# A change to a kernel

A Trainium2 kernel in raw Bass. Each change is traced through the code before it is run; then its result is given, and at the end why.

## The inputs

From the reference program:

~~~python
kernel_name = 'mk_gnn_resnorm_d2_gnn_r8_2baa54'
~~~

The reference program's inputs, by name, type and shape:

~~~text
x: float32 [12500, 128]
src: int32 [412500]
dst: int32 [412500]
edge_attr_4: float32 [412500, 4]
edge_attr_64: float32 [412500, 64]
node_vec1: float32 [12500, 1]
L0_gnn_W1: float32 [128, 128]
L0_gnn_b1: float32 [128]
L0_gnn_W2: float32 [128, 128]
L0_gnn_b2: float32 [128]
L1_gnn_W_sc0: float32 [32, 32]
L1_gnn_W_sc1: float32 [32, 32]
L1_gnn_W_l1_0: float32 [32, 32]
L1_gnn_W_l1_1: float32 [32, 32]
L1_gnn_W_fc1: float32 [64, 64]
L1_gnn_W_fc2: float32 [64, 128]
L1_gnn_W_l2_A0: float32 [32, 32]
L1_gnn_W_l2_B0: float32 [32, 32]
L1_gnn_W_l2_C1: float32 [32, 32]
L1_gnn_W_l2_D1: float32 [32, 32]
L1_gnn_W_l3_A: float32 [32, 1]
L1_gnn_W_l3_B: float32 [32, 1]
~~~

## The kernel

This version passes the check below. Parts that the changes do not touch are left out, as marked.

~~~python
from contextlib import ExitStack
import numpy as np
import concourse.bass as bass
from concourse import mybir
from concourse.alu_op_type import AluOpType as ALU
ACT = mybir.ActivationFunctionType
AX = mybir.AxisListType
F32 = mybir.dt.float32
BF16 = mybir.dt.bfloat16
I32 = mybir.dt.int32
I16 = mybir.dt.int16
F16 = mybir.dt.float16
U8 = mybir.dt.uint8
F32R = mybir.dt.float32r
P = 128
# ... lines 16 to 18 left out
MUL = 32
# ... lines 20 to 22 left out
T = 8
GE = P * T
NG = -(-E // GE)
SLOTS = 8
FAR = 1 << 14
TC = -(-NG // P)
QB = 4
WIDE = P // 2
LAST = (NB + 1) * P - WIDE
# ... lines 32 to 48 left out
UNIT = 4
UNITS_OF = P // UNIT
UBANKS = 2
URING = 3
# ... lines 53 to 58 left out
SPAN = 2 * BLK
# ... lines 60 to 64 left out
USLOTS = 3
# ... lines 66 to 94 left out
def staged_steps(engine, stages, slots=2):
# ... lines 96 to 116 left out
def later(g, n):
    return not isinstance(g, int) or g >= n
# ... lines 119 to 125 left out
        self.engine, self.c = engine, c
# ... lines 127 to 135 left out
class Constants:
    def __init__(self, nc, ctx, c, w):
        self.c, self.w, self.n_loads = c, w, 0
        def sb(name, shape, dt=F32):
            return ctx.enter_context(nc.sbuf_tensor(name, shape, dt))
# ... lines 141 to 159 left out
        self.cleared = sem("weights_cleared")
        self.made = sem("masks_made")
    def make_iotas(self, pool):
        pool.iota(self.iota_i[:], [[1, P]], base=0, channel_multiplier=0).then_inc(self.iotas, 1)
        pool.iota(self.col_i[:], [[1, 1]], base=0, channel_multiplier=1).then_inc(self.iotas, 1)
        pool.iota(self.vec_i[:], [[1, 3], [3, MUL]], base=MUL, channel_multiplier=-1).then_inc(self.iotas, 1)
        pool.iota(self.quad_i[:], [[-MUL, 4]], base=0, channel_multiplier=1).then_inc(self.iotas, 1)
    def load(self, sp):
# ... lines 168 to 187 left out
        sp.wait_ge(self.cleared, 1)
        load(self.l3[0:MUL, 0:1], w["L1_gnn_W_l3_A"])
        load(self.l3[0:MUL, 1:2], w["L1_gnn_W_l3_B"])
        for i in range(2):
            half = slice(ES * i, ES * (i + 1))
            load(c.w_fc1[half, half], w["L1_gnn_W_fc1"])
            for to, at in enumerate((0, 2, 1, 3)):
                load(c.w_fc2[half, P * i + MUL * to:P * i + MUL * (to + 1)],
                     w["L1_gnn_W_fc2"][:, MUL * at:MUL * (at + 1)])
    def make_masks(self, dve):
# ... lines 198 to 200 left out
        dve.memset(c.w_fc2[:], 0.0).then_inc(self.cleared, 1)
        dve.memset(c.one_row[:], 1.0)
        dve.wait_ge(self.iotas, 4)
        dve.tensor_copy(c.iota[:], self.iota_i[:]).then_inc(self.made, 1)
# ... lines 205 to 208 left out
        dve.tensor_scalar(c.ident[:], c.iota[:], self.col[:, 0:1], None, ALU.is_equal)
        dve.tensor_reduce(self.vec_mask[:], self.vec_hit[:], AX.X, ALU.add).then_inc(self.made, 1)
# ... lines 211 to 233 left out
class BoundsTable:
    def __init__(self, nc, ctx, c, dst_groups, bounds_dram, base_dram):
        self.nc = nc
        self.c, self.dst_groups, self.bounds_dram, self.base_dram = c, dst_groups, bounds_dram, base_dram
        def sb(name, shape, dt=F32):
            return ctx.enter_context(nc.sbuf_tensor(name, shape, dt))
# ... lines 240 to 247 left out
        self.base = sb("bt_base", [P, TC])
# ... lines 249 to 255 left out
    def store(self, sp):
        c = self.c
        sp.wait_ge(self.step, 6)
        with self.nc.allow_non_contiguous_dma(reason="a table of a few numbers per partition"):
            sp.dma_start(self.bounds_dram.rearrange("(c p) e -> p c e", p=P), self.bounds[:]).then_inc(self.moved, 16)
            sp.dma_start(self.base_dram.rearrange("(c p) -> p c", p=P), self.base[:]).then_inc(self.moved, 16)
        sp.wait_ge(self.moved, 32)
        sp.dma_start(c.bounds[:], self.bounds_dram.rearrange("(a g) e -> a (g e)", a=1)).then_inc(self.moved, 16)
        sp.dma_start(c.base[:], self.base_dram.partition_broadcast(P)).then_inc(self.moved, 16)
        sp.wait_ge(self.moved, 64)
    def work_out(self, dve):
# ... lines 267 to 277 left out
        dve.tensor_copy(self.base[:], self.least[:]).then_inc(self.step, 1)
        dve.wait_ge(self.step, 3)
        dve.tensor_scalar(self.bounds[:, :, 1], self.most_in[:], 1.0, None, ALU.add).then_inc(self.step, 1)
def find_rows(nc, c, w, coarse, fine, dst_groups, node_vec, bounds_dram, base_dram, row_i, own):
    ctx = ExitStack()
    with ctx:
# ... lines 284 to 289 left out
        def sb(n, shape, dt=F32):
            return ctx.enter_context(nc.sbuf_tensor("w_" + n, shape, dt))
# ... lines 292 to 311 left out
        with nc.Block() as block:
# ... lines 313 to 324 left out
            def _(pool):
                pool.iota(first_i[:], [[OWN, WP]], base=0, channel_multiplier=0).then_inc(iotas, 1)
                pool.iota(own_i[:], [[OWN * P, JG], [1, OWN]], base=0, channel_multiplier=OWN).then_inc(iotas, 1)
# ... lines 328 to 335 left out
            def _(dve):
# ... lines 337 to 356 left out
                for k in range(OWN):
                    last = dve.tensor_tensor(
                        near_lt[:, :, k, :], near_f[:],
                        own[:].rearrange("p (j k) -> p j k", k=OWN)[:, :, k:k + 1].to_broadcast([P, JG, FINE]),
# ... lines 361 to 363 left out
                dve.tensor_reduce(near[:], near_lt[:], AX.X, ALU.add).then_inc(made, 1)
                dve.wait_ge(made, 5)
                dve.tensor_tensor(row_i[:].rearrange("p (j k) -> p j k", k=OWN), near[:],
                                  quad_f[:, :, None].to_broadcast([P, JG, OWN]), ALU.add).then_inc(rows_ready, 1)
# ... lines 368 to 382 left out
def count_edges(nc, c, pairs_of_edges, row_i, own, degree_dram, a_dram):
    ctx = ExitStack()
    with ctx:
        def sb(n, shape, dt=F32):
            return ctx.enter_context(nc.sbuf_tensor("a_" + n, shape, dt))
# ... lines 388 to 413 left out
        sums = [ctx.enter_context(nc.psum_tensor(f"a_sums{i}", [P, UNIT, 256], F32)) for i in range(URING)]
        over_d = ctx.enter_context(nc.psum_tensor("a_over_d", [P, 512], F32))
        turned = ctx.enter_context(nc.psum_tensor("a_turned", [P, 2, 2 * P], F32))
# ... lines 417 to 423 left out
        LINKS = 2
        with nc.Block() as block:
            @block.gpsimd
            def _(pool):
                pool.iota(key_i[:], [[1, KEYS]], base=0, channel_multiplier=0).then_inc(iotas, 1)
                pool.iota(shift_i[:], [[1, 1]], base=-SLOT, channel_multiplier=1).then_inc(iotas, 1)
# ... lines 430 to 455 left out
            def _(dve):
                dve.memset(ones[:], 1.0)
                dve.tensor_copy(lo_tab[:], c.iota[:])
# ... lines 459 to 463 left out
                dve.tensor_scalar(shift[:], upper[:], float(HI), float(MISS), ALU.mult, ALU.add).then_inc(tables, 1)
                dve.wait_ge(tables, 3)
                def split_pair(m):
# ... lines 467 to 473 left out
                    dve.tensor_tensor(hit[:, b], of[:, :, :, 1],
                                      own[:, 2 * m:2 * m + 2, None].to_broadcast([P, 2, SLOT]), ALU.is_equal
                                      ).then_inc(taken, 1)
                    dve.wait_ge(chain, m * LINKS + 1)
                    dve.tensor_copy(lo[:, b], lo_i[:, b]).then_inc(chain, 1)
                    dve.wait_ge(taken, m + 1)
                    dve.scalar_tensor_tensor(key[:, b], hit[:, b], float(-MISS), hi_i[:, b], ALU.mult, ALU.add
                                             ).then_inc(split, 1)
                    dve.tensor_reduce(degree[:, 2 * m:2 * m + 2], hit[:, b], AX.X, ALU.add).then_inc(degree_ready, 1)
                def make_hot(n):
# ... lines 484 to 487 left out
                    for hot, tab, of, cols in ((lo_hot, lo_tab, lo_pair, P), (key_hot, key_tab, key_pair, KEYS)):
                        halves = [P, BATCH, cols // 2, 2]
                        last = dve.tensor_tensor(
                            hot[:, n % 2].rearrange("p s (l k) -> p s l k", k=2),
                            tab[:].rearrange("p (l k) -> p l k", k=2)[:, None].to_broadcast(halves),
                            of[:, m % 3, here, None, :].to_broadcast(halves), ALU.is_equal)
# ... lines 494 to 503 left out
                dve.tensor_reduce(total[:], degree[:], AX.X, ALU.add).then_inc(total_ready, 1)
                dve.wait_ge(all_ready, 1)
                dve.tensor_scalar(c.ok[:], turned[:, 0, 0:1], float(E), None, ALU.is_equal).then_inc(made, 1)
                dve.wait_ge(made, 1)
                dve.tensor_scalar(c.ok_far[:], c.ok[:], float(4 * FAR), None, ALU.mult)
                dve.tensor_scalar(slow[:], c.ok[:], float(1 - NG), float(NG), ALU.mult, ALU.add).then_inc(made, 1)
# ... lines 510 to 512 left out
                dve.tensor_reduce(c.out_degree[:], over_d[:, 0:HI * UNIT].rearrange("p (h d) -> p h d", d=UNIT),
                                  AX.X, ALU.add)
            @block.tensor
            def _(pe):
                def turn(m):
                    pe.wait_ge(chain, (m + 1) * LINKS)
# ... lines 519 to 521 left out
                    pe.transpose(turned[:, 0, 0:P], lo[:, m % 2].rearrange("p h e -> p (h e)"), c.ident[:])
                    pe.transpose(turned[:, 1, 0:P], key[:, m % 2].rearrange("p h e -> p (h e)"), c.ident[:]
# ... lines 524 to 535 left out
                for u in range(ALL):
# ... lines 537 to 541 left out
                    for i in range(UNIT):
                        n = u * UNIT + i
                        mm = pe.matmul(sums[u % URING][:, i, 0:KEYS], lo_hot[:, n // BATCH % 2, n % BATCH],
# ... lines 545 to 554 left out
                pe.matmul(turned[:, 0, 0:1], ones[:], total[:], start=True, stop=True).then_inc(all_ready, 1)
            @block.scalar
            def _(act):
                def keep(m):
# ... lines 559 to 561 left out
                    act.activation(lo_pair[:, m % 3], turned[:, 0, 0:P, None].to_broadcast([P, P, 2]), ACT.Copy)
                    act.activation(key_pair[:, m % 3], turned[:, 1, 0:P, None].to_broadcast([P, P, 2]), ACT.Identity,
# ... lines 564 to 567 left out
                for u in range(ALL):
# ... lines 569 to 573 left out
                    act.activation(
                        a_sb[:, m % 2].rearrange("p h (g d) -> p h g d", g=2)[:, :, :, at * UNIT:(at + 1) * UNIT],
                        sums[u % URING][:, :, 0:KEYS].rearrange("p d (g h) -> p h g d", g=2), ACT.Copy
# ... lines 577 to 579 left out
def norm_degrees(nc, c, edges, degree_dram):
    ctx = ExitStack()
    with ctx:
        def sb(n, shape, dt=F32):
            return ctx.enter_context(nc.sbuf_tensor("s_" + n, shape, dt))
        def sem(n):
            return ctx.enter_context(nc.semaphore("s_" + n))
# ... lines 587 to 599 left out
        turned = ctx.enter_context(nc.psum_tensor("s_turned", [P, 512], F32))
# ... lines 601 to 603 left out
        LINKS = 3
# ... lines 605 to 608 left out
        with nc.Block() as block:
# ... lines 610 to 620 left out
            def _(dve):
                dve.tensor_scalar(degree[:, 0], c.out_degree[:], c.ok[:, 0:1], None, ALU.mult)
                dve.wait_ge(turned_ready, 1)
                dve.tensor_scalar(degree[:, 1], turned[:, 0:NB], c.ok[:, 0:1], None, ALU.mult).then_inc(done, 1)
                dve.wait_ge(done, 1)
                dve.sem_inc(group_past, 1)
                with groups(dve, "dve") as g:
# ... lines 628 to 632 left out
                    dve.wait_ge(chain, dve.snap(g * LINKS + 1))
                    dve.tensor_scalar(hi[:].rearrange("p k t -> p (k t)"), hi_i[:], c.ok_far[:, 0:1], None, ALU.add
                                      ).then_inc(chain, 1)
                    dve.tensor_copy(lo[:].rearrange("p k t -> p (k t)"), lo_i[:])
                    dve.wait_ge(chain, dve.snap(g * LINKS + 2))
                    dve.tensor_tensor(hi[:], hi[:], far[:, None, :].to_broadcast([P, 2, T]), ALU.add).then_inc(chain, 1)
                    dve.wait_ge(chain, dve.snap(g * LINKS + 3))
                    for k in range(2):
                        dve.tensor_tensor(hot_lo[:, k], c.iota[:, None, 0:P].to_broadcast([P, T, P]),
                                          lo[:, k, :, None].to_broadcast([P, T, P]), ALU.is_equal)
                        last = dve.tensor_tensor(hot_hi[:, k], c.iota[:, None, 0:HI].to_broadcast([P, T, HI]),
                                                 hi[:, k, :, None].to_broadcast([P, T, HI]), ALU.is_equal)
                    last.then_inc(hot_ready, 1)
                    dve.wait_ge(counts_ready, dve.snap(g + 1))
                    dve.tensor_tensor(degree[:], degree[:], counts[:, :, 0:HI], ALU.add).then_inc(group_past, 1)
# ... lines 648 to 655 left out
            def _(pe):
                pe.wait_ge(landed, 16)
                pe.transpose(turned[:, 0:NB], rows[:], c.ident[0:NB, 0:NB]).then_inc(turned_ready, 1)
# ... lines 659 to 669 left out
def convolve_counts(nc, c, name, table, a_dram, acc, scaled=None):
    ctx = ExitStack()
    with ctx:
        def sb(n, shape, dt=F32):
            return ctx.enter_context(nc.sbuf_tensor(f"{name}_{n}", shape, dt))
        def sem(n):
            return ctx.enter_context(nc.semaphore(f"{name}_{n}"))
# ... lines 677 to 680 left out
        wide = [sb(f"wide_{n}", [P, USLOTS, 2, SPAN], F32R) for n in ("act", "dve")]
        sums = [ctx.enter_context(nc.psum_tensor(f"{name}_sums{i}", [P, SPAN], F32)) for i in range(2)]
# ... lines 683 to 685 left out
        cleared, ready, lead_ready, part0, part1, sums_kept = [
            sem(n) for n in ("cleared", "ready", "lead_ready", "part0", "part1", "sums_kept")]
# ... lines 688 to 702 left out
        def widen(n, unit):
# ... lines 704 to 707 left out
            return (wide[unit % 2][:, slot, 0:h].rearrange("p h (b d) -> p b h d", b=2)[:, 0:k],
                    raw[:, n % ASLOTS, 0:k, h0:h0 + h, :])
        with nc.Block() as block:
            @block.sync
            def _(sp):
                def load_x(i):
# ... lines 714 to 718 left out
                    if i == NHC - 1:
                        sp.wait_ge(cleared, 1)
# ... lines 721 to 740 left out
            def _(act):
                def take_lead(i):
                    slot = i % XSLOTS
                    if scaled is not None:
                        act.wait_ge(ready, i + 1)
                        for p, s, to in rows(scaled, i):
                            act.dma_start(to, x[p, slot, s]).then_inc(kept[slot], 16)
                    act.wait_ge(lead_ready, i + 1)
                    act.activation(parts[:, 0, i * HCH:(i + 1) * HCH], lead[:].bitcast(F32), ACT.Copy
                                   ).then_inc(part0, 1)
                def keep(s):
                    act.wait_ge(dve_used, 2 * (s + 1) * NHC)
                    g, past = 4 * s, 4 * s + 2 * blocks_of(s)
                    while g < past:
# ... lines 755 to 757 left out
                        mul = act.activation(by_own[:, j, k:k + some],
                                             sums[s % 2][:, at:at + some * P].rearrange("p (k q) -> p k q", q=P),
                                             ACT.Copy, scale=c.ok[:, 0:1])
                        g += some
                    mul.then_inc(sums_kept, 1)
                for n in range(NSPAN * NHC):
# ... lines 764 to 766 left out
                    for k in range(2):
# ... lines 768 to 770 left out
                        to, of = widen(n, 2 * k)
                        act.activation(to, of, ACT.Copy).then_inc(act_wide, 1)
# ... lines 773 to 776 left out
            def _(dve):
                dve.memset(flat[:, NB * P:(NB + 1) * P], 0.0)
                def scale(i):
                    slot = i % XSLOTS
                    if i == NHC - 1:
# ... lines 782 to 785 left out
                        dve.memset(x[:, slot, HCH - 1, :], 0.0).then_inc(cleared, 1)
                    dve.wait_ge(x_landed[slot], rows_of_slot(i))
                    if scaled is not None:
                        dve.tensor_tensor(x[:, slot], x[:, slot],
                                          c.dout[:, i * HCH:(i + 1) * HCH, None].to_broadcast([P, HCH, D]), ALU.mult
                                          ).then_inc(ready, 1)
                def take_lead(i):
                    if i == NHC - 1:
                        dve.wait_ge(cleared, 1)
# ... lines 795 to 805 left out
                scale(0)
                for n in range(NSPAN * NHC):
                    if n < NHC:
                        take_lead(n)
                        if n + 1 < NHC:
                            scale(n + 1)
                        take_rest(n)
                    dve.wait_ge(raw_landed[n % ASLOTS], n // ASLOTS * 16 + 16)
                    for k in range(2):
# ... lines 815 to 817 left out
                        to, of = widen(n, 2 * k + 1)
                        dve.tensor_copy(to, of).then_inc(dve_wide, 1)
            @block.tensor
            def _(pe):
                for s in range(NSPAN):
                    if s >= 2:
                        pe.wait_ge(sums_kept, s - 1)
                    for i in range(NHC):
# ... lines 826 to 830 left out
                        for unit, k in enumerate(UNITS):
                            due = 2 * n + unit // 2
                            pe.wait_ge((act_wide, dve_wide)[unit % 2], due + 1)
                            for j in range(k):
                                for part in range(2):
                                    cols = blocks_of(s) * BLK
                                    mm = pe.matmul(sums[s % 2][:, 0:cols], parts[:, part, h],
                                                   wide[unit % 2][:, due % USLOTS, j, 0:cols],
# ... lines 839 to 841 left out
def convolve_rest(nc, c, name, table, edges, acc):
    ctx = ExitStack()
    with ctx:
        def sb(n, shape, dt=F32):
            return ctx.enter_context(nc.sbuf_tensor(f"{name}_{n}", shape, dt))
        def sem(n):
            return ctx.enter_context(nc.semaphore(f"{name}_{n}"))
# ... lines 849 to 852 left out
        hot = sb("hot", [P, T, WIDE])
        flat = acc[:].rearrange("p b n -> p (b n)")
        sums = ctx.enter_context(nc.psum_tensor(f"{name}_sums", [P, 512], F32))
        ends_landed, rows_landed, rel_ready, hot_ready, sums_ready, sums_added, group_past = [
            sem(n) for n in ("ends_landed", "rows_landed", "rel_ready", "hot_ready", "sums_ready", "sums_added",
# ... lines 858 to 862 left out
        with nc.Block() as block:
# ... lines 864 to 869 left out
            def _(pool):
                landed_reg = pool.alloc_register(f"{name}_pool_landed")
                with groups(pool, "pool") as g:
# ... lines 873 to 875 left out
                    for t in range(T):
# ... lines 877 to 879 left out
                        ).then_inc(rows_landed, 16)
            @block.vector
            def _(dve):
# ... lines 883 to 888 left out
                with groups(dve, "dve") as g:
                    dve.wait_ge(ends_landed, dve.snap(g * 16 + 16))
                    dve.tensor_scalar(rel[:], ends[:, T:2 * T], c.base[:, bass.ds(g, 1)], c.ok_far[:, 0:1],
                                      ALU.subtract, ALU.add).then_inc(rel_ready, 1)
                    dve.reg_add(rels, rels, 1)
                    dve.load([first, past], c.bounds[0:1, bass.ds(g * 2, 2)])
                    with dve.Fori(first, past, WIDE) as at:
                        dve.wait_ge(rel_ready, rels)
                        dve.tensor_tensor(hot[:], c.iota[:, None, 0:WIDE].to_broadcast([P, T, WIDE]),
                                          rel[:, :, None].to_broadcast([P, T, WIDE]), ALU.is_equal
# ... lines 899 to 901 left out
                        dve.tensor_scalar(rel[:], rel[:], float(-WIDE), None, ALU.add).then_inc(rel_ready, 1)
                        dve.reg_add(rels, rels, 1)
                        dve.wait_ge(sums_ready, visits)
                        there = bass.ds(dve.snap(at, min_val=0, max_val=LAST), WIDE)
                        dve.tensor_tensor(flat[:, there], flat[:, there], sums[:, 0:WIDE], ALU.add
# ... lines 907 to 910 left out
            def _(pe):
# ... lines 912 to 914 left out
                with groups(pe, "pe") as g:
                    rows_due = pe.snap(g * (16 * T) + 16 * T)
                    pe.load([first, past], c.bounds[0:1, bass.ds(g * 2, 2)])
                    with pe.Fori(first, past, WIDE):
                        pe.wait_ge(rows_landed, rows_due)
                        pe.wait_ge(hot_ready, visits)
                        for t in range(T):
                            mm = pe.matmul(sums[:, 0:WIDE], rows[:, t, :], hot[:, t, :], start=t == 0, stop=t == T - 1)
                        mm.then_inc(sums_ready, 1)
                        pe.reg_add(visits, visits, 1)
def first_nodes(nc, c, acc, table):
    ctx = ExitStack()
    with ctx:
# ... lines 928 to 931 left out
        agg_ready, prod_ready, bias_ready, made = [
            ctx.enter_context(nc.semaphore("n1_" + n)) for n in ("agg_ready", "prod_ready", "bias_ready", "made")]
        stored = [ctx.enter_context(nc.semaphore(f"n1_stored{i}")) for i in range(2)]
        with nc.Block() as block:
            @block.gpsimd
            def _(pool):
                def body(i, b, blocks):
                    if later(i, 2):
                        pool.wait_ge(made, i - 1)
                    k = len(blocks)
                    pool.tensor_tensor(bias[:, b, 0:k], c.b1[:, None, :].to_broadcast([P, k, D]),
                                       c.dout[:, bass.ds(i * QB, k), None].to_broadcast([P, k, D]),
# ... lines 944 to 946 left out
            def _(act):
                def body(i, b, blocks):
                    if later(i, 2):
                        act.wait_ge(prod_ready, i - 1)
                    act.activation(agg[:, b, 0:len(blocks)], acc[:, bass.ds(i * QB, len(blocks)), :],
                                   ACT.Copy).then_inc(agg_ready, 1)
                node_steps(act, body)
            @block.tensor
            def _(pe):
                def body(i, b, blocks):
                    pe.wait_ge(agg_ready, i + 1)
                    if later(i, 2):
# ... lines 959 to 964 left out
            def _(dve):
                def body(i, b, blocks):
                    if later(i, 2):
# ... lines 968 to 970 left out
                    for j, n in enumerate(blocks):
                        last = dve.scalar_tensor_tensor(out[0:n, b, j], prod[b][0:n, j, :],
                                                        c.dinout[0:n, bass.ds(i * QB + j, 1)], bias[0:n, b, j],
                                                        ALU.mult, ALU.add)
# ... lines 975 to 988 left out
class Norm:
    def __init__(self, nc, ctx, name):
        sb = lambda n, shape: ctx.enter_context(nc.sbuf_tensor(name + n, shape, F32))
# ... lines 992 to 1015 left out
    def take_root(self, act, i, b, blocks):
        act.wait_ge(self.var_ready, i + 1)
        if later(i, 2):
# ... lines 1019 to 1030 left out
    def apply_scaled(self, act, y, out, i, b, blocks):
        act.wait_ge(self.shift_ready, i + 1)
        for j, n in enumerate(blocks):
            last = act.activation(out[0:n, j], y[0:n, j], ACT.Identity, bias=self.shift[0:n, b, j:j + 1],
                                  scale=self.rstd[0:n, b, j:j + 1])
# ... lines 1036 to 1042 left out
def second_nodes(nc, c, x, acc, x1_dram, table, skip_dram):
    ctx = ExitStack()
    with ctx:
        def sb(n, shape):
            return ctx.enter_context(nc.sbuf_tensor("n2_" + n, shape, F32))
        def sem(n):
            return ctx.enter_context(nc.semaphore("n2_" + n))
# ... lines 1050 to 1058 left out
        turned = ctx.enter_context(nc.psum_tensor("n2_turned", [P, QB, P], F32))
        both = [ctx.enter_context(nc.psum_tensor(f"n2_both{b}", [P, QB, 2 * D], F32)) for b in range(2)]
# ... lines 1061 to 1067 left out
        with nc.Block() as block:
            @block.sync
            def _(sp):
                def load(i, slot, blocks):
                    if later(i, AHEAD):
# ... lines 1073 to 1091 left out
            def _(act):
                act.wait_ge(s.set_up, 1)
                def stage_sums(i, b, blocks):
                    if later(i, 2):
                        act.wait_ge(prod_ready, i - 1)
                    act.activation(agg[:, b, 0:len(blocks)], acc[:, bass.ds(i * QB, len(blocks)), :], ACT.Copy
                                   ).then_inc(agg_ready, 1)
                def turn(i, b, blocks):
                    act.wait_ge(turned_ready, i + 1)
                    if later(i, 2):
                        act.wait_ge(both_ready, i - 1)
                    act.activation(x1t[:, b, 0:len(blocks)], turned[:, 0:len(blocks)], ACT.Copy
                                   ).then_inc(x1t_ready, 1)
                def scale_features(i, b, blocks):
                    act.wait_ge(both_ready, i + 1)
                    if later(i, 2):
                        act.wait_ge(feat_stored[b], (i - b) * 16)
                    for j, n in enumerate(blocks):
                        last = act.activation(feat[0:n, b, j], both[b][0:n, j, :], ACT.Copy,
                                              scale=c.node_vec[0:n, bass.ds(i * QB + j, 1)])
# ... lines 1112 to 1115 left out
            def _(pe):
                def convolve(i, b, blocks):
                    pe.wait_ge(agg_ready, i + 1)
                    if later(i, 2):
# ... lines 1120 to 1123 left out
                def turn(i, b, blocks):
                    pe.wait_ge(x1_ready, i + 1)
                    if later(i, 1):
                        pe.wait_ge(x1t_ready, i)
                    for j, n in enumerate(blocks):
                        mm = pe.transpose(turned[:, j, 0:n], x1[0:n, b, j], c.ident[0:n, 0:n])
                    mm.then_inc(turned_ready, 1)
                def features(i, b, blocks):
                    pe.wait_ge(x1t_ready, i + 1)
                    if later(i, 2):
# ... lines 1134 to 1140 left out
            def _(pool):
                def add_bias(i, slot, blocks):
# ... lines 1143 to 1147 left out
                    if later(i, 2):
                        pool.wait_ge(y_ready, i - 1)
                    if blocks[-1] == P:
                        last = pool.tensor_tensor(xb[:, b], xin[:, slot], c.b2[:, None, :].to_broadcast([P, QB, D]),
                                                  ALU.add)
                    else:
                        for j, n in enumerate(blocks):
                            last = pool.tensor_tensor(xb[0:n, b, j], xin[0:n, slot, j], c.b2[0:n], ALU.add)
                    last.then_inc(xb_ready, 1)
                staged_steps(pool, [add_bias], AHEAD)
            @block.vector
            def _(dve):
                dve.memset(turned[:], 0.0)
                s.clear(dve)
                def residual(i, b, blocks):
                    dve.wait_ge(xb_ready, i + 1)
                    dve.wait_ge(prod_ready, i + 1)
                    if later(i, 2):
                        dve.wait_ge(x1_ready, i - 1)
                    for j, n in enumerate(blocks):
                        last = dve.scalar_tensor_tensor(y[0:n, b, j], prod[b][0:n, j, :],
                                                        c.din[0:n, bass.ds(i * QB + j, 1)], xb[0:n, b, j],
                                                        ALU.mult, ALU.add)
                    last.then_inc(y_ready, 1)
                    dve.wait_ge(s.set_up, 1)
                    dve.wait_ge(y_ready, i + 1)
                    s.statistics(dve, y[:, b], i, b, blocks)
                def normalise(i, b, blocks):
                    s.invert_root(dve, i, b, blocks)
                    if later(i, 2):
                        dve.wait_ge(turned_ready, i - 1)
                        dve.wait_ge(x1_stored[b], (i - b) * 8)
                    s.apply(dve, y[:, b], x1[:, b], i, b, blocks).then_inc(x1_ready, 1)
                staged_steps(dve, [residual, normalise])
def product_edges(nc, c, table, edges, attr, scalars, acc):
    ctx = ExitStack()
    with ctx:
        def sb(n, shape, dt=F32):
            return ctx.enter_context(nc.sbuf_tensor("t_" + n, shape, dt))
        def ps(n, shape=(P, 512)):
            return ctx.enter_context(nc.psum_tensor("t_" + n, list(shape), F32))
        def sem(n):
            return ctx.enter_context(nc.semaphore("t_" + n))
        ends = sb("ends", [P, SLOTS, 2 * T], I32)
        attrs = sb("attrs", [P, SLOTS, T, 4])
        scal = sb("scal", [P, SLOTS, T * ES])
# ... lines 1194 to 1201 stand in the diff
        msg_bc = sb("msg_bc", [P, 2, T, D])
# ... lines 1203 to 1208 stand in the diff
        loaded = [sem(f"loaded{i}") for i in range(SLOTS)]
        rows_landed = [sem(f"rows_landed{i}") for i in range(SLOTS)]
        groups_past, cleared, rel_ready, hot_ready, sums_ready, sums_added = [
            sem(n) for n in ("groups_past", "cleared", "rel_ready", "hot_ready", "sums_ready", "sums_added")]
        turned_ready, scal_t_ready, layer1_ready, hidden_ready, weight_ready, msg_ready, chain_sem = [
            sem(n) for n in ("turned_ready", "scal_t_ready", "layer1_ready", "hidden_ready", "weight_ready",
                             "msg_ready", "chain")]
        ad_ready = sem("ad_ready")
        with nc.Block() as block:
            @block.sync
            def _(sp):
                past_reg, landed_reg = sp.alloc_register("t_sp_past"), sp.alloc_register("t_sp_landed")
                def body(g, slot, r):
                    at = g * GE if not isinstance(g, int) else min(g * GE, E - GE)
                    if later(g, SLOTS):
                        past = worked_out(sp, past_reg, g - (SLOTS - 1))
                        landed = worked_out(sp, landed_reg, r * (16 * T))
                        sp.wait_ge(turned_ready, past)
                    sp.dma_start(scal[:, slot], scalars[bass.ds(at, GE), :].rearrange("(p t) e -> p (t e)", t=T)
                                 ).then_inc(loaded[slot], 16)
                    if later(g, SLOTS):
                        sp.wait_ge(groups_past, past)
                        sp.wait_ge(rows_landed[slot], landed)
                    sp.dma_start(ends[:, slot, :], edges[bass.ds(g, 1)].rearrange("a p e -> p (a e)")
                                 ).then_inc(loaded[slot], 16)
                    if later(g, SLOTS):
                        sp.wait_ge(msg_ready, past)
                    sp.dma_start(attrs[:, slot].rearrange("p t k -> p (t k)"),
                                 attr[bass.ds(at, GE), :].rearrange("(p t) e -> p (t e)", t=T)
                                 ).then_inc(loaded[slot], 16)
                split_groups(sp, body)
            @block.gpsimd
            def _(pool):
                landed_reg, past_reg = pool.alloc_register("t_pool_landed"), pool.alloc_register("t_pool_past")
                def body(g, slot, r):
                    landed = worked_out(pool, landed_reg, r * 48 + 48)
                    past = worked_out(pool, past_reg, g - (SLOTS - 1))
                    pool.wait_ge(loaded[0], 48)
                    pool.wait_ge(loaded[slot], landed)
                    if later(g, SLOTS):
                        pool.wait_ge(msg_ready, past)
                    for t in range(T):
                        pool.indirect_dma_start(
                            out=rows[:, slot, t, :], out_offset=None, in_=table,
                            in_offset=bass.IndirectOffsetOnAxis(ap=ends[:, slot, t:t + 1], axis=0),
                        ).then_inc(rows_landed[slot], 16)
                split_groups(pool, body)
            @block.scalar
            def _(act):
                def turn(g):
                    act.wait_ge(turned_ready, g + 1)
                    if later(g, 1):
                        act.wait_ge(layer1_ready, g)
                    act.activation(scal_t[:], turned[:], ACT.Copy).then_inc(scal_t_ready, 1)
                def hide(g):
                    act.wait_ge(layer1_ready, g + 1)
                    if later(g, 1):
                        act.wait_ge(weight_ready, g)
                    act.activation(hidden[:], layer1[:], ACT.Silu, scale=0.125).then_inc(hidden_ready, 1)
                def scale_ad(g, slot, r):
                    act.wait_ge(loaded[slot], r * 48 + 48)
# ... lines 1270 to 1279 stand in the diff
                scale_ad(0, 0, 0)
                hide(1)
                def body(g, slot, r):
                    if not isinstance(g, int) or g + 2 < NG:
                        turn(g + 2)
                    if not isinstance(g, int) or g + 1 < NG:
                        scale_ad(g + 1, (slot + 1) % SLOTS, r + (slot + 1) // SLOTS)
                    if not isinstance(g, int) or g + 2 < NG:
                        hide(g + 2)
                split_groups(act, body)
            @block.tensor
            def _(pe):
                visits = pe.alloc_register("t_pe_visits")
                bounds = Bounds(pe, "t_pe_bound", c)
                bounds.load(0, 0)
                side = pe.alloc_register("t_pe_side")
                pe.reg_mov(visits, 1)
                pe.reg_mov(side, 0)
                def turn(g, slot, r):
                    pe.wait_ge(loaded[slot], r * 48 + 48)
                    if later(g, 1):
                        pe.wait_ge(scal_t_ready, g)
                    for j in range(T // 2):
                        mm = pe.transpose(turned[:, j * P:(j + 1) * P], scal[:, slot, j * P:(j + 1) * P],
                                          c.ident[:])
                    mm.then_inc(turned_ready, 1)
                def layer_1(g):
                    pe.wait_ge(scal_t_ready, g + 1)
                    if later(g, 1):
                        pe.wait_ge(hidden_ready, g)
                    pe.matmul(layer1[:], c.w_fc1[:], scal_t[:], start=True, stop=True).then_inc(layer1_ready, 1)
                def layer_2(g, b):
                    pe.wait_ge(hidden_ready, g + 1)
                    if later(g, 2):
                        pe.wait_ge(msg_ready, g - 1)
                    for j in range(T // 2):
                        mm = pe.matmul(weight[b][:, 2 * j:2 * j + 2, :], hidden[:, j * P:(j + 1) * P],
                                       c.w_fc2[:], start=True, stop=True)
                    mm.then_inc(weight_ready, 1)
                turn(0, 0, 0)
                layer_1(0)
                turn(1, 1, 0)
                layer_2(0, 0)
                layer_1(1)
                def body(g, slot, r):
                    first, past = bounds.of(slot)
                    if not isinstance(g, int) or g + 2 < NG:
                        turn(g + 2, (slot + 2) % SLOTS, r + (slot + 2) // SLOTS)
                    if not isinstance(g, int) or g + 1 < NG:
                        layer_2(g + 1, (slot + 1) % 2)
                    bounds.load_next(g, slot)
                    if not isinstance(g, int) or g + 2 < NG:
                        layer_1(g + 2)
                    msg_due = pe.snap(g + 1)
                    with pe.Fori(first, past, WIDE):
                        of = pe.snap(side, min_val=0, max_val=1)
                        pe.wait_ge(msg_ready, msg_due)
                        pe.wait_ge(hot_ready, visits)
                        for t in range(T):
                            pe.matmul(sums[:, of, 0:WIDE], msg_ad[:, slot % 2, t, :], hot[:, of, t, :],
                                      start=t == 0, stop=t == T - 1)
                        for t in range(T):
                            mm = pe.matmul(sums[:, of, WIDE:2 * WIDE], msg_bc[:, slot % 2, t, :], hot[:, of, t, :],
                                           start=t == 0, stop=t == T - 1)
                        mm.then_inc(sums_ready, 1)
                        pe.reg_mod(side, visits, 2)
                        pe.reg_add(visits, visits, 1)
                split_groups(pe, body)
            @block.vector
            def _(dve):
# ... lines 1350 to 1355 stand in the diff
                side = dve.alloc_register("t_dve_side")
                side_before = dve.alloc_register("t_dve_side_before")
                bounds = Bounds(dve, "t_dve_bound", c)
                bounds.load(0, 0)
                dve.reg_mov(visits, 0)
                dve.reg_mov(rels, 0)
                dve.reg_mov(before, LAST)
                dve.reg_mov(side, 0)
                dve.reg_mov(side_before, 1)
                LINKS = 4
                flat = acc[:].rearrange("p k b n -> p k (b n)")
                def add_sums():
                    at = bass.ds(dve.snap(before, min_val=0, max_val=LAST), WIDE)
                    of = dve.snap(side_before, min_val=0, max_val=1)
                    dve.wait_ge(sums_ready, visits)
                    dve.wait_ge(sums_added, visits)
                    dve.tensor_tensor(flat[:, :, at], flat[:, :, at],
                                      sums[:, of, 0:2 * WIDE].rearrange("p (k d) -> p k d", k=2), ALU.add
                                      ).then_inc(sums_added, 1)
                def messages(g, slot, r):
# ... lines 1376 to 1382 stand in the diff
                    wide = [P, T, 3, MUL]
                    dve.wait_ge(loaded[slot], r * 48 + 48)
# ... lines 1385 to 1405 stand in the diff
                def body(g, slot, r):
                    first, past = bounds.of(slot)
                    messages(g, slot, r)
                    dve.wait_ge(loaded[slot], r * 48 + 48)
                    dve.wait_ge(rel_ready, rels)
                    dve.tensor_scalar(rel[:], ends[:, slot, T:2 * T], c.base[:, bass.ds(g, 1)], None,
                                      ALU.subtract).then_inc(rel_ready, 1)
                    dve.reg_add(rels, rels, 1)
# ... lines 1414 to 1420 stand in the diff
                        dve.reg_add(visits, visits, 1)
                        dve.reg_add(rels, rels, 1)
                        dve.reg_mov(before, at)
                        dve.reg_mov(side_before, side)
                        dve.reg_mod(side, visits, 2)
                        dve.wait_ge(hot_ready, visits)
                        dve.tensor_scalar(rel[:], rel[:], float(-WIDE), None, ALU.add).then_inc(rel_ready, 1)
                    dve.sem_inc(groups_past, 1)
                split_groups(dve, body)
                add_sums()
def last_nodes(nc, c, acc_ad, acc_bc, x1_dram, skip_dram, out_dram):
    ctx = ExitStack()
    with ctx:
        def sb(n, shape):
            return ctx.enter_context(nc.sbuf_tensor("n3_" + n, shape, F32))
        def sem(n):
            return ctx.enter_context(nc.semaphore("n3_" + n))
        W = D + 1
        agg = sb("agg", [P, 2, 2, QB, P])
        x1 = sb("x1", [P, AHEAD, QB, D])
        skip = sb("skip", [P, AHEAD, QB, D])
        turned_skip = sb("turned_skip", [P, QB, D])
        mix = sb("mix", [P, 2, QB, D])
        y = sb("y", [P, AHEAD, QB, D])
        out = sb("out", [P, 2, QB, D])
        raw, angle, turns, whole, r1, r2, r3, fold, cos_arg, sin_arg, cos, sin, sin_vec = [
            sb(n, [P, NB]) for n in ("raw", "angle", "turns", "whole", "r1", "r2", "r3", "fold", "cos_arg",
                                     "sin_arg", "cos", "sin", "sin_vec")]
        s = Norm(nc, ctx, "n3_")
        conv = [ctx.enter_context(nc.psum_tensor(f"n3_conv{b}", [P, 2, 512], F32)) for b in range(2)]
        agg_ready, conv_ready, conv_kept, angles, trig_ready, mix_ready, y_ready, out_ready, tail = [
            sem(n) for n in ("agg_ready", "conv_ready", "conv_kept", "angles", "trig_ready", "mix_ready",
                             "y_ready", "out_ready", "tail")]
        skip_turned = sem("skip_turned")
        s.semaphores(sem)
        landed = [sem(f"landed{i}") for i in range(AHEAD)]
        stored = [sem(f"stored{i}") for i in range(2)]
        with nc.Block() as block:
            @block.sync
            def _(sp):
                def load(i, slot, blocks):
                    if later(i, AHEAD):
# ... lines 1463 to 1475 left out
            def _(act):
                def stage_sums(i, b, blocks):
                    k = len(blocks)
                    if later(i, 2):
                        act.wait_ge(conv_ready, i - 1)
                    act.activation(agg[:, b, 0, 0:k], acc_ad[:, bass.ds(i * QB, k), :], ACT.Copy)
                    act.activation(agg[:, b, 1, 0:k], acc_bc[:, bass.ds(i * QB, k), :], ACT.Copy
# ... lines 1483 to 1488 left out
                def normalise(i, slot, blocks):
                    b = slot % 2
                    if later(i, 2):
# ... lines 1492 to 1495 left out
            def _(pool):
                pool.wait_ge(trig_ready, 2)
                def mixed(i, slot, blocks):
# ... lines 1499 to 1505 left out
                    if later(i, 1):
                        pool.wait_ge(mix_ready, i)
                    for p, sl in parts:
                        rows, k = p.stop, sl.stop - sl.start
                        last = pool.tensor_tensor(
                            turned_skip[p, sl], skip[p, slot, sl],
                            cos[p, bass.ds(i * QB + sl.start, k), None].to_broadcast([rows, k, D]), ALU.mult)
                    last.then_inc(skip_turned, 1)
                    pool.wait_ge(skip_turned, i + 1)
                    if later(i, 2):
                        pool.wait_ge(y_ready, i - 1)
                    for p, sl in parts:
                        last = pool.tensor_tensor(mix[p, b, sl], turned_skip[p, sl], x1[p, slot, sl], ALU.add)
# ... lines 1519 to 1521 left out
            def _(pe):
                def body(i, b, blocks):
                    pe.wait_ge(agg_ready, i + 1)
                    if later(i, 2):
                        pe.wait_ge(conv_kept, i - 1)
                    for j, n in enumerate(blocks):
                        to = conv[b][0:n, j // 2, (j % 2) * W:(j % 2 + 1) * W]
                        pe.matmul(to, agg[:, b, 0, j, 0:n], c.w_ad[:], start=True, stop=False)
                        mm = pe.matmul(to, agg[:, b, 1, j, 0:n], c.w_bc[:], start=False, stop=True)
# ... lines 1531 to 1533 left out
            def _(dve):
# ... lines 1535 to 1551 left out
                link(2, dve.tensor_scalar(turns[:], angle[:], 1.0 / (2 * PI), ROUND, ALU.mult, ALU.add))
                link(3, dve.tensor_scalar(whole[:], turns[:], -ROUND, None, ALU.add))
                link(4, dve.scalar_tensor_tensor(r1[:], whole[:], -TAU_A, angle[:], ALU.mult, ALU.add))
                link(5, dve.scalar_tensor_tensor(r2[:], whole[:], -TAU_B, r1[:], ALU.mult, ALU.add))
                link(6, dve.scalar_tensor_tensor(r3[:], whole[:], -TAU_C, r2[:], ALU.mult, ALU.add))
                link(7, dve.scalar_tensor_tensor(fold[:], r3[:], -1.0, r3[:], ALU.mult, ALU.max))
                link(8, dve.tensor_scalar(cos_arg[:], fold[:], -1.0, PI / 2, ALU.mult, ALU.add))
# ... lines 1559 to 1561 left out
                def residual(i, slot, blocks):
                    b = slot % 2
                    dve.wait_ge(mix_ready, i + 1)
                    if later(i, AHEAD):
                        dve.wait_ge(out_ready, i - (AHEAD - 1))
                    for j, n in enumerate(blocks):
                        at = bass.ds(i * QB + j, 1)
                        last = dve.scalar_tensor_tensor(y[0:n, slot, j], acc_ad[0:n, at, :].rearrange("p a d -> p (a d)"),
                                                        sin_vec[0:n, at], mix[0:n, b, j], ALU.mult, ALU.add)
# ... lines 1571 to 1574 left out
                def normalise(i, slot, blocks):
                    if later(i, 2):
# ... lines 1577 to 1579 left out
def gnn_kernel(nc, x, edges, pairs_of_edges, coarse, fine, dst_groups, attr, scalars, node_vec, w, out):
# ... lines 1581 to 1592 left out
    with ctx:
        def sb(name, shape, dt=F32):
            return ctx.enter_context(nc.sbuf_tensor(name, shape, dt))
# ... lines 1596 to 1600 left out
        c.iota = sb("c_iota", [P, P])
# ... lines 1602 to 1610 left out
        c.base = sb("c_base", [P, TC * P])
# ... lines 1612 to 1670 left out
~~~

## The check

Each version is built for the chip and then run in the instruction-level simulator with its race detector on. The run must end, and the outputs must be finite and agree with the reference within bounds. A version can fail by a data race, a semaphore race, a deadlock, NaN or inf, wrong values, a read of memory that it has not written, or a refusal by the build. The simulator fills memory that was never written with NaN and refuses most reads of bytes that still belong to an earlier tile.

## Change 1, to the kernel above

~~~diff
--- before.py
+++ after.py
@@ -1194,8 +1194,7 @@
         rows = sb("rows", [P, SLOTS, T, D])
         scal_t = sb("scal_t", [P, T // 2 * P])
         hidden = sb("hidden", [P, T // 2 * P])
-        ad = sb("ad", [P, 2, T, 2 * MUL])
-        g0e = sb("g0e", [P, T, 3, MUL])
+        cg = sb("cg", [P, T, MUL])
         ge = sb("ge", [P, T, 3, MUL])
         dot = sb("dot", [P, T, MUL])
         msg_ad = sb("msg_ad", [P, 2, T, D])
@@ -1203,6 +1202,8 @@
         rel = sb("rel", [P, T])
         hot = sb("hot", [P, 2, T, WIDE])
         sums = ps("sums", (P, 2, 512))
+        OF_E1, OF_IOTA = 2 * WIDE, 2 * WIDE + 3 * T
+        columns = sums[:, 0, OF_IOTA:OF_IOTA + WIDE]
         turned = ps("turned")
         layer1 = ps("layer1")
         weight = [ps(f"weight{i}", (P, T, 4 * MUL)) for i in range(2)]
@@ -1270,10 +1271,13 @@
                     if later(g, 2):
                         act.wait_ge(msg_ready, g - 1)
                     act.wait_ge(weight_ready, g + 1)
+                    act.activation(sums[:, slot % 2, OF_E1:OF_E1 + 3 * T].rearrange("p (t k) -> p t k", k=3),
+                                   attrs[:, slot, :, 1:4], ACT.Copy)
                     for t in range(T):
-                        mul = act.activation(ad[:, slot % 2, t], weight[slot % 2][:, t, 0:2 * MUL], ACT.Copy,
-                                             scale=attrs[:, slot, t, 0:1])
+                        w = weight[slot % 2][:, t, 0:2 * MUL]
+                        mul = act.activation(w, w, ACT.Copy, scale=attrs[:, slot, t, 0:1])
                     mul.then_inc(ad_ready, 1)
+                act.wait_ge(cleared, 1)
                 turn(0)
                 hide(0)
                 turn(1)
@@ -1350,6 +1354,8 @@
                 dve.memset(acc[:], 0.0)
                 dve.memset(sums[:], 0.0).then_inc(cleared, 1)
                 dve.wait_ge(cleared, 1)
+                dve.tensor_scalar(columns, c.iota[:, 0:WIDE], 0.0, None, ALU.add).then_inc(cleared, 1)
+                dve.wait_ge(cleared, 2)
                 visits = dve.alloc_register("t_dve_visits")
                 rels = dve.alloc_register("t_dve_rels")
                 before = dve.alloc_register("t_dve_before")
@@ -1376,7 +1382,8 @@
                     b = slot % 2
                     w = weight[b]
                     e0 = attrs[:, slot, :, 0:1]
-                    e1 = attrs[:, slot, :, 1:4]
+                    ad = w[:, :, 0:2 * MUL]
+                    e1 = sums[:, b, OF_E1:OF_E1 + 3 * T].rearrange("p (t k) -> p t k", k=3)
                     g0 = rows[:, slot, :, 0:MUL]
                     g1 = rows[:, slot, :, MUL:D].rearrange("p t (k u) -> p t k u", k=3)
                     base = g * LINKS
@@ -1385,21 +1392,21 @@
                     dve.wait_ge(rows_landed[slot], r * (16 * T) + 16 * T)
                     if later(g, 1):
                         dve.wait_ge(msg_ready, g)
+                    dve.wait_ge(ad_ready, g + 1)
                     dve.tensor_tensor(ge[:], g1, e1[:, :, :, None].to_broadcast(wide), ALU.mult
                                       ).then_inc(chain_sem, 1)
-                    dve.tensor_tensor(g0e[:], g0[:, :, None, :].to_broadcast(wide),
-                                      e1[:, :, :, None].to_broadcast(wide), ALU.mult).then_inc(chain_sem, 1)
-                    dve.wait_ge(ad_ready, g + 1)
+                    dve.tensor_tensor(cg[:], w[:, :, 2 * MUL:3 * MUL], g0, ALU.mult).then_inc(chain_sem, 1)
                     dve.tensor_tensor(msg_ad[:, b, :, MUL:D].rearrange("p t (k u) -> p t k u", k=3),
-                                      ad[:, b, :, None, MUL:2 * MUL].to_broadcast(wide), g1, ALU.mult)
-                    dve.tensor_tensor(msg_ad[:, b, :, 0:MUL], ad[:, b, :, 0:MUL], g0, ALU.mult
+                                      ad[:, :, None, MUL:2 * MUL].to_broadcast(wide), g1, ALU.mult)
+                    dve.tensor_tensor(msg_ad[:, b, :, 0:MUL], ad[:, :, 0:MUL], g0, ALU.mult
                                       ).then_inc(chain_sem, 1)
                     bounds.load_next(g, slot)
                     dve.wait_ge(chain_sem, base + 3)
                     dve.tensor_reduce(dot[:], ge[:].rearrange("p t k u -> p t u k"), AX.X, ALU.add
                                       ).then_inc(chain_sem, 1)
                     dve.tensor_tensor(msg_bc[:, b, :, MUL:D].rearrange("p t (k u) -> p t k u", k=3),
-                                      w[:, :, None, 2 * MUL:3 * MUL].to_broadcast(wide), g0e[:], ALU.mult)
+                                      cg[:, :, None, :].to_broadcast(wide),
+                                      e1[:, :, :, None].to_broadcast(wide), ALU.mult)
                     dve.wait_ge(chain_sem, base + 4)
                     dve.tensor_tensor(msg_bc[:, b, :, 0:MUL], w[:, :, 3 * MUL:4 * MUL], dot[:], ALU.mult
                                       ).then_inc(msg_ready, 1)
@@ -1414,7 +1421,7 @@
                     with dve.Fori(first, past, WIDE) as at:
                         to = dve.snap(side, min_val=0, max_val=1)
                         dve.wait_ge(rel_ready, rels)
-                        dve.tensor_tensor(hot[:, to], c.iota[:, None, 0:WIDE].to_broadcast([P, T, WIDE]),
+                        dve.tensor_tensor(hot[:, to], columns[:, None, :].to_broadcast([P, T, WIDE]),
                                           rel[:, :, None].to_broadcast([P, T, WIDE]), ALU.is_equal
                                           ).then_inc(hot_ready, 1)
                         add_sums()
~~~

### Trace

1. The diff, in its order.
 - Buffers: SBUF `ad` and `g0e` go, and `cg` [P, T, MUL] comes in.
 - PSUM names: `OF_E1 = 2 * WIDE` = 128 and `OF_IOTA` = 128 + 24 = 152. `columns` is `sums[:, 0, 152:216]`, inside bank 0 of `sums`.
 - Scalar: `scale_ad` now copies `attrs[..., 1:4]` into `sums[:, slot % 2, 128:152]` and scales `weight` in place. A wait on `cleared` >= 1 precedes `turn(0)`.
 - Vector setup: an op writes `columns` and raises `cleared` to 2.
 - `messages`: `ad` and `e1` are PSUM views. The `ad_ready` wait moves before `ge`, and `cg` replaces `g0e`.
 - Vector loop: `hot` is built from `columns` instead of `c.iota`.

2. Sizes. `sums` is [P, 2, 512] fp32, which is 2048 bytes per side, so side 0 and side 1 are one bank each. Matmul output takes columns 0:128, e1 takes 128:152 and columns takes 152:216, so no bytes overlap. SBUF shrinks: `ad` was 2*8*64*4 = 4096 bytes and `g0e` 3072, while `cg` is 1024.

3. Operand legality. Does any Vector instruction now take two tensors from PSUM? `ge` takes g1 (SBUF) and e1 (PSUM). `cg` takes w (PSUM) and g0 (SBUF). Both `msg_ad` ops take ad (PSUM) and a rows view. The upper `msg_bc` takes cg (SBUF) and e1 (PSUM), and `hot` takes columns (PSUM) and rel (SBUF). Each has one PSUM tensor, and the PSUM writes are fp32 from Scalar or Vector. Legal throughout.

4. First writes. `columns` is written after `cleared` 1 and first read after `dve.wait_ge(cleared, 2)`. e1 of group g is written by Scalar before the eight scalings, the last of which raises `ad_ready` to g + 1. `dve.wait_ge(ad_ready, g + 1)` now precedes `ge`, and the Trainium skill's PSUM page gives Scalar a strict FIFO queue. The data is there when it is read.

5. Reuse. For g = 2, `scale_ad` rewrites e1 on side 0, last read by messages(0). `act.wait_ge(msg_ready, g - 1)` = 1 waits for the final op of messages(0), issued behind the e1 reads on the Vector queue. The in-place `weight[0]` is refilled by `layer_2(2, 0)` only after `msg_ready` >= 1, and Scalar scales it after `weight_ready` >= 3. Vector reads the last quarters after `ad_ready`. Those bytes are ordered.

6. Chain counts. ge, cg and the lower `msg_ad` give three increments and dot the fourth, so LINKS = 4 still holds. `base + 3` covers ge and cg before dot and the upper `msg_bc`; `base + 4` covers dot. `cg` of g + 1 is written after `msg_ready` >= g + 1 (the wait for that trip), past the earlier read. `cleared` only rises, so the Scalar wait >= 1 stays valid when it reaches 2.

7. Accumulation bits. A `start=True` matmul into side 0 clears has_written bits over the bank, not the data. Nothing accumulates onto e1 or columns, so their values survive.

8. Deadlock. Does the earlier `ad_ready` wait close a cycle? For g = 0, Scalar's `scale_ad(0,0,0)` needs `weight_ready` 1 from `layer_2(0, 0)`, which needs `hidden_ready` 1 and, before it on the queue, `scal_t_ready`. None of these needs messages(0). In a middle trip g, `scale_ad(g)` needs `msg_ready` g - 1, already reached. The `cleared` wait depends only on the Vector memset. No cycle.

9. Bank timing is the next question: can one engine touch bank 0 while the tensor engine writes sums there? Take visit 1: side is 0, so Vector builds `hot[:, 0]` from `columns` and raises `hot_ready` to 1. The tensor engine passes `pe.wait_ge(hot_ready, visits)` with visits = 1, `msg_ready` already due, and starts sixteen matmuls into `sums[:, 0, 0:128]`, bank 0.

10. Vector meanwhile runs `add_sums()` for visit 1 with visits = 0: `sums_ready` >= 0 and `sums_added` >= 0 are both free, and it reads side 1. It then sets visits = 1 and side = 1, waits for `hot_ready` 1 (its own increment) and shifts rel. On visit 2, if it is in the same group, the only wait before the `hot[:, 1]` op is on `rel_ready`, again its own. That op reads `columns`, bank 0, while the tensor engine may still be in visit 1's matmuls into bank 0. The `dve.wait_ge(sums_ready, visits)` with value 1 comes inside the `add_sums` after this read. Nothing orders the pair.

11. Later visits. At visit 3, side 0, Vector reads `columns` after `add_sums` of visit 2 had `sums_ready` >= 1; only visit 2's matmuls, in bank 1, may be running. At visit 4 the read of bank 0 can meet visit 3's matmuls in bank 0. So every even visit repeats the exposure, including when visit 2 opens the next group.

12. Does disjointness of columns excuse it? The Trainium skill's page on PSUM says no: a TensorE write and a VectorE read in one bank and quadrant collide even at disjoint columns, and the guard must be by bank. All 128 partitions are used, so every quadrant is shared. In the earlier text `c.iota` was in SBUF, and the sums read by Vector were on the other side from the one being written.

13. The e1 accesses have the same flaw. `scale_ad(g + 1)` in body g writes bank (g + 1) % 2 once `weight_ready` reaches g + 2, raised by `layer_2(g + 1)` just before the tensor engine's loop for g. That loop writes alternating sides by visit parity, not group parity. Nor is Scalar's write held away from Vector's `columns` or `add_sums` reads. The e1 reads in messages can meet the last visit's matmuls of the preceding group too.

14. Weighing: values, counts and byte lifetimes look sound, and no refusal is visible. The fault is unordered cross-engine access to the `sums` banks, clearest as Vector's `columns` read in visit 2 against visit 1's matmuls. The forecast is a race report for a PSUM bank conflict. The remaining doubt is whether the detector works by bank or by byte; the check's class for races names bank conflicts.

Verdict before the run: it fails with a data race (chance of passing: 7 in 100).

### Result

The version failed with a data race.

~~~text
PsumBankConflict: PSUM bank conflict (core 0): Activation WRITE(t_sums) and the earlier DVE WRITE(t_sums) both use PSUM bank 0, partitions 0-31, and nothing orders them: the earlier instruction is DVE instruction #3197 and engine Activation is only synchronized with DVE instructions through #3196.
Prior Instruction I-46779 : DVE TensorScalarPtr wait:S[t_cleared]>=1 out=[dt.float32@t_sums_set+152:[[1024, 128], [1, 64]]] in=[dt.float32@c_iota_set:[[128, 128], [1, 64]], 0] op0=AluOpType.add reverse0=False op1=AluOpType.bypass reverse1=False apply_transpose=False is_tensor_scalar_addr=False is_scalar_tensor_tensor=False is_tensor_tensor_scan=False negate_second_output=False  update:S[t_cleared]++1
Current Instruction I-44507 : ACT Activation wait:S[t_weight_ready]>=1 out=[dt.float32@t_sums_set+128:[[1024, 128], [1, 24]]] in=[dt.float32@t_attrs_set+1:[[256, 128], [4, 8], [1, 3]], 0, 1, 0] func=ActivationFunctionType.Copy 
~~~

## Trying a fix

Step 13 found it: Activation I-44507 writes e1 (`t_sums_set+128`) in bank 0, unordered after DVE I-46779's `columns` write (`+152`). Vector must write e1 itself after `sums_ready` reaches `visits`; the `columns` reads of steps 9 to 11 need that wait too. No other PSUM bank has room.

~~~diff
--- before.py
+++ after.py
@@ -1272,11 +1272,8 @@
                         act.wait_ge(msg_ready, g - 1)
                     act.wait_ge(weight_ready, g + 1)
-                    act.activation(sums[:, slot % 2, OF_E1:OF_E1 + 3 * T].rearrange("p (t k) -> p t k", k=3),
-                                   attrs[:, slot, :, 1:4], ACT.Copy)
                     for t in range(T):
                         w = weight[slot % 2][:, t, 0:2 * MUL]
                         mul = act.activation(w, w, ACT.Copy, scale=attrs[:, slot, t, 0:1])
                     mul.then_inc(ad_ready, 1)
-                act.wait_ge(cleared, 1)
                 turn(0)
                 hide(0)
@@ -1369,5 +1366,5 @@
                 dve.reg_mov(side, 0)
                 dve.reg_mov(side_before, 1)
-                LINKS = 4
+                LINKS = 5
                 flat = acc[:].rearrange("p k b n -> p k (b n)")
                 def add_sums():
@@ -1394,4 +1391,7 @@
                         dve.wait_ge(msg_ready, g)
                     dve.wait_ge(ad_ready, g + 1)
+                    dve.wait_ge(sums_ready, visits)
+                    dve.tensor_copy(e1, attrs[:, slot, :, 1:4]).then_inc(chain_sem, 1)
+                    dve.wait_ge(chain_sem, base + 1)
                     dve.tensor_tensor(ge[:], g1, e1[:, :, :, None].to_broadcast(wide), ALU.mult
                                       ).then_inc(chain_sem, 1)
@@ -1402,5 +1402,5 @@
                                       ).then_inc(chain_sem, 1)
                     bounds.load_next(g, slot)
-                    dve.wait_ge(chain_sem, base + 3)
+                    dve.wait_ge(chain_sem, base + 4)
                     dve.tensor_reduce(dot[:], ge[:].rearrange("p t k u -> p t u k"), AX.X, ALU.add
                                       ).then_inc(chain_sem, 1)
@@ -1408,5 +1408,5 @@
                                       cg[:, :, None, :].to_broadcast(wide),
                                       e1[:, :, :, None].to_broadcast(wide), ALU.mult)
-                    dve.wait_ge(chain_sem, base + 4)
+                    dve.wait_ge(chain_sem, base + 5)
                     dve.tensor_tensor(msg_bc[:, b, :, 0:MUL], w[:, :, 3 * MUL:4 * MUL], dot[:], ALU.mult
                                       ).then_inc(msg_ready, 1)
@@ -1422,4 +1422,5 @@
                         to = dve.snap(side, min_val=0, max_val=1)
                         dve.wait_ge(rel_ready, rels)
+                        dve.wait_ge(sums_ready, visits)
                         dve.tensor_tensor(hot[:, to], columns[:, None, :].to_broadcast([P, T, WIDE]),
                                           rel[:, :, None].to_broadcast([P, T, WIDE]), ALU.is_equal
~~~

Scalar no longer touches `sums`. Past matmuls finish before Vector writes e1 or reads `columns`; later ones wait for `msg_ready` and `hot_ready`, raised behind those accesses. The matmuls waited for already have their inputs, so no cycle forms. The copy is a fifth chain link, so the thresholds become 1, 4 and 5. The remaining risks are a conflict in the in-place `weight` scaling and the extra register expression; both look small. Chance of passing: 86 in 100.

The patched version passed the check.

The pass confirms that the checker accepts the new order; the patched version was not run on a chip. The patch cures the fault but orders more than needed: the `sums_ready` waits also hold Vector back when the last matmuls were in the other bank. The two waits were not tested apart. Step 13 named Vector's "reads", not its `columns` write. "Vector must write e1 itself" is too strong: Scalar could, behind a further semaphore.

## Why change 1 failed

Vector's memset raises `cleared` to 1 and the `columns` write raises it to 2. Scalar's only setup wait is `act.wait_ge(cleared, 1)`, which leaves out the second write. `weight_ready` does not bring it in either: on the printed lines the path through `turn`, `layer_1`, `hide` and `layer_2` waits on nothing that follows `columns`.

The deciding rule is the message's, and the Trainium skill's PSUM page agrees: order two engines by bank and quadrant, not by address, because an overlap in time there is a hardware error on a chip. Before the change Scalar did not touch `sums` in these lines, and e1 was read from `attrs` in SBUF.

Whether the reported startup pair or the later `columns` reads beside matmuls overlap in time on a chip was not measured.

The trace in hindsight. Steps 9 to 12 had the deciding kind of fault: unordered engines sharing a `sums` bank. The reported pair is another one, from startup, which step 13 came near.

Step 6 says of `cleared` that "the Scalar wait >= 1 stays valid when it reaches 2". As a count that holds, since the second increment cannot upset a wait for the first. As an order it is not enough: value 1 covers the memset, and the `columns` write needs 2.

The result settles that the checker works by bank, the doubt left in step 14. That step's support, "the check's class for races names bank conflicts", is false: the printed check names "a data race" and no bank. The visit 2 read against visit 1's matmuls follows from the printed waits, but the message does not show it. In the patched version `dve.wait_ge(sums_ready, visits)` before the `hot` op orders it.

To carry over. When constants or scratch move into spare columns of a PSUM bank, list every engine that touches that bank and check order by bank and quadrant, setup writes included. If setup gains a second increment, check whether each waiter's old threshold still covers every write that it must follow.
